# A change to a kernel

A Trainium2 kernel in Tile. Each change is traced through the code before it is run; then its result is given, and at the end why.

## The kernel

This version passes the check below. Parts that the changes do not touch are left out, as marked.

~~~python
import math
from contextlib import ExitStack
import concourse.bass as bass
import concourse.tile as tile
from concourse import mybir
from concourse.masks import make_identity
from concourse._compat import with_exitstack
F32 = mybir.dt.float32
BF16 = mybir.dt.bfloat16
F16 = mybir.dt.float16
F8 = mybir.dt.float8e4
I32 = mybir.dt.int32
# ... lines 13 to 20 left out
G = 4
# ... lines 22 to 26 left out
EARLY = (6, 38)
MADE_AT = 64
FIRST_AT = 112
EARLY_AT = 250
def _edges_below(n, E, N):
    f = math.sqrt(min(n, N) / N)
    return E * f, Z_SIGMA * math.sqrt(E * f * (1.0 - f))
def _edges_between(lo, hi, E, N):
    p = math.sqrt(min(hi, N) / N) - math.sqrt(lo / N)
    return E * p + Z_SIGMA * math.sqrt(E * p * (1.0 - p))
# ... lines 37 to 48 left out
        pw = pp.tile([P, 1], F32, name="pw_f")
        nc.tensor.matmul(pw, ones, worst, start=True, stop=True)
        odd = fp.tile([P, 1], F32, name="odd")
        nc.vector.tensor_scalar(odd, pw, 1.0, None, op0=ALU.min)
# ... lines 53 to 64 left out
):
# ... lines 66 to 70 left out
    NT = (N + P - 1) // P
# ... lines 72 to 74 left out
    T = (E + P - 1) // P
# ... lines 76 to 81 left out
    EX = JR * P * P
# ... lines 83 to 111 left out
    k_of = [math.ceil(_edges_between(lo, hi, E, N) / P) for lo, hi in zip(first_of, first_of[1:])]
# ... lines 113 to 144 left out
    with tc.tile_pool(name="pads", bufs=1) as pp:
# ... lines 146 to 178 left out
    LOOKS = ((0, 13), (13, 25), (25, 37), (37, NT))
# ... lines 180 to 186 left out
    at = 0
    for g0, g1 in g_of:
        m_at.append(at)
        at += g1 - g0 + 1
# ... lines 191 to 197 left out
    def bank(pool, tag, name, shape=None, bufs=None):
        t = pool.tile([P, FH], F32, tag=one_tag.get(id(pool), tag), name=name, **({"bufs": bufs} if bufs else {}))
        if shape is None:
            return t
        n = math.prod(shape)
# ... lines 203 to 283 left out
    def build_narrow(d, keys, pool, psb, copies):
        sk, mk, r0 = keys
        work = []
        held = {}
        for v in range(WT2):
# ... lines 289 to 302 left out
            def run(v=v):
# ... lines 304 to 320 left out
                def look(n):
                    s0, s1 = LOOKS[n]
                    at = NW1 + len(LOOKS) * (d - H1) + n
                    many = pool.tile([P, 13, P], BF16, name="many", bufs=1)
                    nc.scalar.activation(many[:, : s1 - s0, :], A[:, s0:s1, :], AF.Relu,
                                         bias=less, accum_out=most[:, at : at + 1])
# ... lines 327 to 336 left out
    class Hub:
        def __init__(self, work=(), look=LOOK):
            self.look = look
            self.work, self.hot_at = [], []
            self.done = 0
# ... lines 342 to 351 left out
        def left(self):
            return len(self.work) - self.done
        def rest(self):
            at = set(self.hot_at[: self.hot])
            return [(None if i in at else w[0], w[1])
                    for i, w in enumerate(self.work) if i >= self.done]
        def advance(self, to):
            while self.done < min(to, len(self.work)):
                if self.work[self.done][0]:
                    self.passed += 1
                while self.hot < min(self.passed + self.look, len(self.hot_at)):
                    self.work[self.hot_at[self.hot]][0]()
                    self.hot += 1
                self.work[self.done][1]()
                self.done += 1
    def sums(pool, psg, table, F, srcT, keyT, jb, h, done, deep, hub, wait=0, counts=0, todo=None, rest=0,
# ... lines 368 to 374 left out
        before = hub.done
# ... lines 376 to 387 left out
        for g in range(g_of[h][0], NG):
            pg = bank(psg, "pg", "pg", (2 * F if wide else F + counts,))
            n = min(G, T - g * G)
            for k in range(n):
# ... lines 392 to 407 left out
                at = j - j0 + 1
                if at > wait:
                    hub.advance(before + math.ceil((len(hub.work) - before) * (at - wait)
# ... lines 411 to 421 left out
            for d in range(h, NT):
# ... lines 423 to 433 left out
                if g == g1:
                    todo.append(done(d, acc.pop(d)))
# ... lines 436 to 442 left out
    def dense(ss, block, rows, F, psd, done, extra=0, wide=False):
        hold = {}
        def run(s):
# ... lines 446 to 458 left out
            if s == ss[-1]:
                done(hold[0])
        return [lambda s=s: run(s) for s in ss]
    G2 = 2
    upto2 = ctx.enter_context(ExitStack())
    ahead = upto2.enter_context(tc.tile_pool(name="ahead", bufs=1, side="right"))
    xpool = upto2.enter_context(tc.tile_pool(name="xrows", bufs=3, side="right"))
    srcI = ahead.tile([P, T], I32, name="srcIf")
    same = ahead.tile([P, T], F32, name="samef")
# ... lines 468 to 471 left out
        t = xpool.tile([P, G2, FH], F32, name="X2").rearrange("p a b -> p (a b)")
# ... lines 473 to 510 left out
    layer1 = ctx.enter_context(ExitStack())
# ... lines 512 to 532 left out
    with ExitStack() as pro:
# ... lines 534 to 787 left out
        for d in range(H1, NT):
            last = d == NT - 1
            ends = (g_of[d][0] * G * P, EX if last else (g_of[d][1] + 1) * G * P,
                    offs[b_of[d][0]], EX if last else offs[b_of[d][1] + 1])
            for k in range(4):
                nc.gpsimd.memset(lim[:, k, d : d + 1], float(ends[k]))
        for g in range(NT // LG):
# ... lines 795 to 800 left out
            made.advance(part0 * (g + 1) // (NT // LG))
# ... lines 802 to 809 left out
    with ExitStack() as on:
# ... lines 811 to 868 left out
    layer1.close()
# ... lines 870 to 957 left out
    with tc.tile_pool(name="fl2c", bufs=1) as ck, ExitStack() as late:
        pst = psm = late.enter_context(tc.tile_pool(name="pst2", bufs=3, space=PSUM))
        one_tag[id(pst)] = "pw"
        psd = late.enter_context(tc.tile_pool(name="psd2", bufs=2, space=PSUM))
        psb = late.enter_context(tc.tile_pool(name="psb2", bufs=2, space=PSUM))
        psr = late.enter_context(tc.tile_pool(name="psr2", bufs=1, space=PSUM))
# ... lines 964 to 972 left out
        xmore = late.enter_context(tc.tile_pool(name="xrows2", bufs=3))
# ... lines 974 to 1014 left out
        wk = late.enter_context(tc.tile_pool(name="fl2", bufs=2))
        top = late.enter_context(ExitStack())
# ... lines 1017 to 1053 left out
                t = wk.tile([P, FH], F32, name="tot", bufs=4)
                nc.gpsimd.indirect_dma_start(
                    out=t, out_offset=None, in_=rows2[0 : run_at[b] + n_of[b], :],
                    in_offset=bass.IndirectOffsetOnAxis(ap=rows_of[b][:, d : d + 1], axis=0),
                )
                tots.append(t)
            th = wk.tile([P, 2 * KI, P], F32, name="th2", bufs=2)
            nc.scalar.dma_start(th, tab_t[d].rearrange("p (k n) -> p k n", n=P))
            return tots, th
        def done2(d):
            tots, th = totals(d)
            for _ in range(6):
                yield
            hm = tots[0]
            for t in tots[1:]:
                nc.vector.tensor_tensor(hm, hm, t, op=ALU.max)
            yield
            pt = bank(pst, "pt", "pt_hTf", (KH, P))
            for j in range(KH):
                nc.tensor.transpose(pt[:, j, :], hm[:, j * P : (j + 1) * P], ident)
            yield
            hT = wk.tile([P, KH, P], F32, name="hTf")
            nc.scalar.copy(hT, pt)
            yield
            pm = bank(psm, "pm", "pm_prf")
            for k in range(KI):
                nc.tensor.matmul(pm, th[:, k, :], usA[:, k, :], start=(k == 0), stop=False)
            yield
            for k in range(KI):
                nc.tensor.matmul(pm, th[:, KI + k, :], usB[:, k, :], start=False, stop=False)
            yield
            for c in range(KH):
                nc.tensor.matmul(pm, hT[:, c, :], un[:, c, :], start=False, stop=(c == KH - 1))
                if c == 1:
                    yield
            yield
            yield
            yield
            r3 = early_pool[0].tile([P, 3 * FH], BF16, name="r3", bufs=2 * BATCH + 1)
            hi, mid, lo = (r3[:, i * FH : (i + 1) * FH] for i in range(3))
            nc.scalar.copy(hi, pm)
            yield
            yield
            if d < H3:
                add3(d, pm)
            pr = wk.tile([P, FH], F32, name="prf")
            nc.vector.tensor_sub(pr, pm, hi)
            yield
            nc.scalar.copy(mid, pr)
            yield
            yield
            nc.vector.tensor_sub(lo, pr, mid)
            nc.sync.dma_start(tab_r[d * P : (d + 1) * P, :], r3)
            if EARLY[0] <= d < EARLY[1]:
                ready.append((d, r3))
                if len(ready) == BATCH or d == EARLY[0]:
                    early_products()
            yield
        BATCH = 4
        ready = []
        early = Hub()
        early_pool = []
        summed = []
        def take_sums():
            while summed:
                add3(*summed.pop(0))
        def early_products():
            batch = dict(ready)
            ss = sorted(batch)
            ready.clear()
            for d in range(H3):
                got = {}
                def load(d=d, got=got):
                    got[0] = early_pool[0].tile([P, BATCH, P], F8, name="ae", bufs=LOOK + 3)
                    nc.sync.dma_start(got[0][:, : len(ss), :].bitcast(BF16),
                                      tab_a[d, :, ss[0] : ss[-1] + 1, :])
                work = dense(ss, lambda s, got=got: got[0][:, s - ss[0], :],
                             lambda s: batch[s], FH, psd, lambda v, d=d: summed.append((d, v)))
                def then(w):
                    take_sums()
                    w()
                early.add([(load, work[0])] + [lambda w=w, i=i: then(w) if i == 1 else w()
# ... lines 1136 to 1141 stand in the diff
            for ds in (range(H1, H3), range(H3, H4))
        )
        hub = Hub(first + rest, 12)
        def step(put, held, st, row):
            nc.vector.scalar_tensor_tensor(put, held, st, row, op0=ALU.mult, op1=ALU.max)
        def stored(b, r0, rows):
            n = rows.shape[1]
            nc.sync.dma_start(
                runs[b][r0 * P : (r0 + n) * P, :].rearrange("(g p) f -> p g f", p=P), rows)
        tiles, begun2 = [], 0
        ends = []
        now = []
        at = 0
        for b in reversed(range(NB)):
            tb = BLOCKS[b]
            t0 = offs[b] // P
            run = psr.tile([P, FH], F32, name="run")
            for s0 in range(0, tb, G2):
                X = (xmore if at // G2 % 2 else xpool).tile([P, G2, FH], F32, name="X2")
                for k in range(G2):
                    t = t0 + s0 + k
                    nc.gpsimd.indirect_dma_start(
                        out=X[:, k, :], out_offset=None, in_=tab_p,
                        in_offset=bass.IndirectOffsetOnAxis(ap=srcI[:, t : t + 1], axis=0),
                    )
                    row, st = X[:, k, :], same[:, t : t + 1]
                    if s0 + G2 >= tb:
                        step(row, X[:, 0, :] if k else run, st, row)
                        if k:
                            stored(b, s0 // 2, X)
                    elif k == 0 and s0:
                        step(run, run, st, row)
                    elif k:
                        held = run if s0 else X[:, 0, :]
                        if s0 == 0:
                            step(run, held, st, row)
                        step(X[:, 0, :], row, st, held)
                        if s0:
                            step(run, run, st, row)
                        stored(b, s0 // 2, X[:, :1, :])
                    at += 1
                    if at > 8:
                        next(steps, None)
                        if todo and next(todo[0], 0) == 0:
                            todo.pop(0)
                    if at == MADE_AT:
                        for _ in steps:
                            pass
                        top.close()
                        early_pool.append(
                            top.enter_context(tc.tile_pool(name="early3", bufs=1)))
                    if at <= EARLY_AT:
                        hub.advance(math.ceil(len(first) * max(0, at - 16) / (EARLY_AT - 16)))
                    else:
                        hub.advance(len(first) + math.ceil(
                            len(rest) * (at - EARLY_AT) / (T - 100 - EARLY_AT)))
                    early.advance(early.done + math.ceil(early.left() / 40))
                    if s0 + k > 2 and ends and next(ends[0], 0) == 0:
                        ends.pop(0)
                        tiles += [d for d in reversed(range(NT)) if b_of[d][0] == last_b]
                    if tiles and not ends and begun2 < NT * (at - FIRST_AT) / (T - 20 - FIRST_AT):
                        now.append(done2(tiles.pop(0)))
                        begun2 += 1
                    for g in list(now):
                        if next(g, 0) == 0:
                            now.remove(g)
            end = carry(b, X[:, 1, :])
            next(end)
            ends.append(end)
            last_b = b
        for _ in end:
            pass
        tiles += [d for d in reversed(range(NT)) if b_of[d][0] == 0]
        while tiles or now:
            if tiles and len(now) < 2:
                now.append(done2(tiles.pop(0)))
            for g in list(now):
                if next(g, 0) == 0:
                    now.remove(g)
        for f in copies:
# ... lines 1222 to 1227 stand in the diff
    upto2.close()
    def stream(pool, chunks):
        got = {}
        where = {(d, s): i for i, (d, s0, s1) in enumerate(chunks) for s in range(s0, s1)}
        def load(i):
            if i >= len(chunks):
                return
            d, s0, s1 = chunks[i]
            got[i] = pool.tile([P, 7, P], F8, name="ac", bufs=5)
            t = got[i][:, : s1 - s0, :]
            nc.scalar.dma_start(t.bitcast(BF16), tab_a[d, :, s0:s1, :])
        for i in range(4):
            load(i)
        def block(d, s):
            i = where[d, s]
            if s == chunks[i][1]:
                load(i + 4)
            return got[i][:, s - chunks[i][1], :]
        return block
    def resident(pool, table, F, s0, s1):
        zt = pool.tile([P, s1 - s0, 3 * F], BF16, name=f"zt{s0}", bufs=1)
        nc.sync.dma_start(zt, table[s0 * P : s1 * P, :].rearrange("(c p) f -> p c f", p=P))
        return {s: zt[:, s - s0, :] for s in range(s0, s1)}
    with ExitStack() as on:
        psd = on.enter_context(tc.tile_pool(name="psd3", bufs=2, space=PSUM))
        psg = on.enter_context(tc.tile_pool(name="psg3", bufs=3, space=PSUM))
        psm = on.enter_context(tc.tile_pool(name="psm3", bufs=2, space=PSUM))
        zk = on.enter_context(tc.tile_pool(name="fz4", bufs=1))
        Z4 = {}
        z4_kept = ((13, 20), (20, 27), (27, 34), (34, 41), (41, 45))
        z4_late = ((0, 7), (7, 13), (45, NT))
        for s0, s1 in z4_kept:
            zt = zk.tile([P, s1 - s0, 3 * FO], BF16, name=f"zt{s0}", bufs=1)
            Z4.update({s: zt[:, s - s0, :] for s in range(s0, s1)})
        with tc.tile_pool(name="fl3", bufs=2) as wk:
            def done3(d, acc):
                q = wk.tile([P, FH], F32, name="q", bufs=2)
                if d < H3:
                    nc.vector.tensor_add(q, acc, acc3[d])
                    nc.vector.scalar_tensor_tensor(q, q, rgcn[:, d : d + 1], qrow,
                                                   op0=ALU.mult, op1=ALU.add)
                else:
                    if d in Z3:
                        z = Z3[d]
                    else:
                        z = wk.tile([P, 3 * FH], BF16, name="zown", bufs=2)
                        nc.sync.dma_start(z, tab_r[d * P : (d + 1) * P, :])
                        yield 1
                        yield 1
                        yield 1
                    own = bank(psm, "pm", "pm_own")
                    for part in range(3):
                        nc.tensor.matmul(own, ident_b, z[:, part * FH : (part + 1) * FH],
                                         start=(part == 0), stop=(part == 2))
                    yield 1
                    nc.vector.tensor_add(acc, acc, own)
                    nc.vector.scalar_tensor_tensor(q, acc, rgcn[:, d : d + 1], qrow,
                                                   op0=ALU.mult, op1=ALU.add)
                q3 = Z4[d] if d in Z4 else wk.tile([P, 3 * FO], BF16, name="q3")
                parts(q[:, FO:], FO, q3)
                nc.sync.dma_start(tab_s[d * P : (d + 1) * P, :], q3)
                nc.sync.dma_start(xq[d * P : (d + 1) * P, :], q[:, :FO])
                yield 1
            late = ((EARLY[1], 44), (44, NT), (0, EARLY[0]))
            Z3 = {}
            for s0, s1 in late:
                Z3.update(resident(wk, tab_r, FH, s0, s1))
            block = stream(wk, [(d, s0, s1) for d in range(H3) for s0, s1 in late])
            todo = []
            work = []
            for d in range(H3):
                work += dense([s for s0, s1 in late for s in range(s0, s1)], lambda s, d=d: block(d, s), lambda s: Z3[s], FH, psd,
                              lambda acc, d=d: todo.append(done3(d, acc)))
            sums(wk, psg, tab_r, FH, srcE, keyE, jb, H3, done3, 11, Hub(work), wait=14, todo=todo)
        settle(zk, on.enter_context(tc.tile_pool(name="flp", bufs=1, space=PSUM)))
        with tc.tile_pool(name="fl4", bufs=2) as wk:
            def done4(d, acc):
                n = P if d < NFULL else NREM
                xr = wk.tile([P, FI], F32, name="xr4", bufs=3)
                nc.scalar.dma_start(xr[:n, :], x[d * P : d * P + n, :])
# ... lines 1308 to 1332 left out
            hub.advance(2 * nk)
# ... lines 1334 to 1338 left out
def general_path(
    ctx: ExitStack,
# ... lines 1341 to 1360 left out
):
# ... lines 1362 to 1366 left out
    NT = (N + P - 1) // P
    NFULL = N // P
    NREM = N - NFULL * P
    T = (E + P - 1) // P
# ... lines 1371 to 1403 left out
    before = const.tile([P, P], F32, name="before")
    nc.vector.tensor_scalar(before, diff, 0.0, None, op0=ALU.is_gt)
# ... lines 1406 to 1409 left out
    same = const.tile([P, T], F32, name="same")
# ... lines 1411 to 1418 left out
    with tc.tile_pool(name="edges", bufs=1) as ep:
# ... lines 1420 to 1440 left out
        pw = psh.tile([P, 1], F32, tag="ph", name="pw")
        nc.tensor.matmul(pw, ones, nwrong, start=True, stop=True)
        passF = ep.tile([P, 1], F32, name="passF")
        nc.vector.tensor_scalar(passF, pw, 1.0, float(KEY_BITS), op0=ALU.min, op1=ALU.mult)
# ... lines 1445 to 1449 left out
        with tc.tile_pool(name="sort", bufs=1) as sp:
# ... lines 1451 to 1517 left out
    with tc.tile_pool(name="cm", bufs=1) as cp:
# ... lines 1519 to 1560 left out
    gather1 = ctx.enter_context(ExitStack())
    x1p = gather1.enter_context(tc.tile_pool(name="x1", bufs=4))
    hpool = gather1.enter_context(tc.tile_pool(name="hp", bufs=2))
    with tc.tile_pool(name="ln", bufs=3) as lp:
# ... lines 1565 to 1625 left out
    def carry(last, run, F, op):
        with tc.tile_pool(name="carry", bufs=1) as cp:
# ... lines 1628 to 1659 left out
    def total(pool, run, i, F, bufs=6):
        t = pool.tile([P, F], F32, name="tot", bufs=bufs)
# ... lines 1662 to 1676 left out
    def self_part():
        with tc.tile_pool(name="self", bufs=2) as sp:
# ... lines 1679 to 1697 left out
    def weight_products():
        with tc.tile_pool(name="wt", bufs=1) as wp:
# ... lines 1700 to 1760 left out
    def node_rows():
        with tc.tile_pool(name="nr", bufs=1) as np_:
# ... lines 1763 to 1804 left out
    gather1.close()
    node_rows()
    with tc.tile_pool(name="l1", bufs=2) as wk:
# ... lines 1808 to 1832 left out
    with tc.tile_pool(name="x2", bufs=6) as xp:
        aggregate(xp, tab_hp, run_h, FH, 2, ALU.max)
    with tc.tile_pool(name="l2", bufs=2) as wk:
# ... lines 1836 to 1844 left out
    with tc.tile_pool(name="x3", bufs=6) as xp:
        aggregate(xp, tab_pr, run_h, FH, 2, ALU.add)
    with tc.tile_pool(name="l3", bufs=3) as wk:
# ... lines 1848 to 1858 left out
    with tc.tile_pool(name="x4", bufs=6) as xp:
        aggregate(xp, tab_q, run_i, FO, 4, ALU.add)
    with tc.tile_pool(name="l4", bufs=3) as wk:
# ... lines 1862 to 1894 left out
~~~

## The check

Each version is built for the chip and then run in the instruction-level simulator with its race detector on. The run must end, and the outputs must be finite and agree with the reference within bounds. A version can fail by a data race, a semaphore race, a deadlock, NaN or inf, wrong values, a read of memory that it has not written, or a refusal by the build. The simulator fills memory that was never written with NaN and refuses most reads of bytes that still belong to an earlier tile. Tile gives a tile its slot at its first write; tiles of one tag take their slots in the order in which the code first writes them, while other ready work may be reordered; a deadlock over slots is found when the kernel is built.

## Change 1, to the kernel above

~~~diff
--- before.py
+++ after.py
@@ -1136,6 +1136,8 @@
                                                for i, w in enumerate(work[1:])])
         todo = [chains(), node_rows(wk, psm)]
         steps = products2(wpool)
+        in_order = late.enter_context(ExitStack())
+        in_order.enter_context(tc.manual_schedule(engines={mybir.EngineType.DVE, mybir.EngineType.Activation, mybir.EngineType.PE}))
         copies = []
         first, rest = (
             [w for d in ds for w in build_narrow(d, (skR, mkR, RB1), wk, psb, copies)]
@@ -1222,6 +1224,7 @@
             f()
         early.advance(len(early.work))
         take_sums()
+        in_order.close()
         nc.vector.tensor_scalar(most[:, :NW1], most[:, :NW1], less, None, op0=ALU.add)
         nc.vector.tensor_reduce(bad[:, 3:4], most, AX.X, ALU.max)
         nc.vector.tensor_scalar(bad[:, 3:4], bad[:, 3:4], 0.0, None, op0=ALU.is_gt)
~~~

### Trace

1. The diff has two hunks.
   - Hunk 1, after `steps = products2(wpool)`: opens `tc.manual_schedule(engines={DVE, Activation, PE})` on a new ExitStack nested in `late`. It adds no operand, buffer, bank, tag, shape or index, and acts on the emission order of three engines.
   - Hunk 2, after `take_sums()`: closes that stack before the `most` / `bad` arithmetic.

2. What is pinned? `products2`, `chains` and `node_rows` are advanced or drained by `next(steps, None)`, `next(todo[0], 0)` and `for _ in steps`, all after the entry. If generators, as those calls suggest, their instructions fall inside the region; their bodies are left out. GpSimd and Sync stay free, so the X gathers, `tots` gathers, `stored` writes and `r3` stores are still chosen by readiness. `nc.scalar.dma_start(th, ...)` sits on Activation and becomes pinned.

3. Data and semaphores: could fixed order remove a wait? No access moves in the source, and Tile still derives every dependency and wait from tile history, so races, stale reads and changed values have no source here. Values are the same operations on the same tiles.

4. The real question is slots. In code order, a tile's first write must not need a release whose last accessor comes later on a pinned engine, behind work that itself waits for that write. First `psd` (2 banks). A chain's end does `summed.append((d, v))`; the next chain's `work[0]` takes the second bank, and `then(w) if i == 1` runs `take_sums()` at `work[2]`. Chain n is freed before chain n+2 starts.

5. That needs at least three blocks per batch. EARLY = (6, 38) gives 32 tiles, descending: 37..34 first, 9..6 last, eight batches of BATCH = 4. `d == EARLY[0]` fires when the list already holds 4. `take_sums()` after the final `early.advance` takes the last sum. This closes.

6. `psr`, one bank, `run`: the block's last `step(row, X[:, 0, :] if k else run, ...)` reads it before the next block's `step(run, held, ...)` writes. Both are DVE, in code order, so the single slot turns over.

7. `ae` has LOOK+3 slots; its loads are on Sync, unpinned, and Hub issues them LOOK hot items ahead. `r3` has 2*BATCH+1 = 9 slots, readers at most a batch or two behind. Neither holds a pinned engine in a visible cycle.

8. `th2` has 2 slots. A `done2` loads at step 0, yields six times, takes the max, transposes at about step 7, copies hT at 8, and reads the second half of th at 10. A third start within about ten steps places its th DMA on Activation ahead of the first tile's hT copy. Is that a cycle? With starts at consecutive trips, PE order is pt1, pt2, then pm1 with pt3; the shared tag "pw" has 3 banks. pt3 waits for pt1's copy, the copy waits behind th3, and th3 waits for the th matmuls behind pt3. That would be a deadlock.

9. Do starts bunch so? They are paced by `begun2 < NT * (at - FIRST_AT) / (T - 20 - FIRST_AT)`, one per several trips if T is several times NT. Only `not ends` holds them back, during a carry, whose length is left out. A carry lasting one or two intervals yields two quick starts, the previous one being past step 10 by then. Three would need a longer stall or a late first carry. NT, T and BLOCKS are not printed, so this stays possible and unproved.

10. The tail loop has `len(now) < 2`, so it opens no third tile itself: th1, th2, pt1, pt2, then pm1, and pm2 after hT copy 1 frees a bank. Two slots suffice in strict order.

11. `hTf` and `prf` have 2 slots and short lives; pm lives from about step 9 to 19, so two pm and one pt fit 3 banks at the paced rate. `tot` with 4 slots is written by unpinned GpSimd.

12. `top.close()` at MADE_AT = 64 follows draining `steps`, so the earlier users precede the `early3` tiles in code order. `in_order.close()` runs while the pools of `late` are still open.

13. Forecast: races, wrong values and unwritten reads have no source. The riskiest place is the pinned th load with two slots; the pacing on `begun2` and the tail's `len(now) < 2` keep it closed on the likely numbers. The failure left over is a slot deadlock at build. A pass is somewhat likelier.

Verdict before the run: it passes the check (chance of passing: 60 in 100).

### Result

The version deadlocked.

~~~text
DeadlockException: Deadlock detected!
Tile ae_21057 (needed by I-21058, InstDMACopy from kernel.py::1128) is waiting for a slot of tag 'ae' (without tag= or offset=, a tile's tag is its name) of pool 'early3' (bufs=7); all of that tag's slots are held by ae_20949, ae_20951, ae_20953, ae_20955, ae_20957, ae_20992, ae_21023.
Tile th2_20701 (needed by I-20702, InstDMACopy from kernel.py::1061) is waiting for a slot of tag 'th2' (without tag= or offset=, a tile's tag is its name) of pool 'fl2' (bufs=2); all of that tag's slots are held by th2_20674, th2_20690.
Tile pt_hTf_20775 (needed by I-20776, InstMatmult from kernel.py::1073) is waiting for a slot of tag 'pw' of pool 'pst2' (bufs=3); all of that tag's slots are held by pm_prf_20770, pt_hTf_20746, pt_hTf_20759.
Tile tot_21129 (needed by I-21132, InstDMACopy from kernel.py::1055) is waiting for a slot of tag 'tot' (without tag= or offset=, a tile's tag is its name) of pool 'fl2' (bufs=4); all of that tag's slots are held by tot_20697, tot_20709, tot_20728, tot_20916.
Tile X2_21084 (needed by I-21087, InstDMACopy from kernel.py::1165) is waiting for a slot of tag 'X2' (without tag= or offset=, a tile's tag is its name) of pool 'xrows' (bufs=3); all of that tag's slots are held by X2_20893, X2_20944, X2_21018.
Tile X2_21115 (needed by I-21118, InstDMACopy from kernel.py::1165) is waiting for a slot of tag 'X2' (without tag= or offset=, a tile's tag is its name) of pool 'xrows2' (bufs=3); all of that tag's slots are held by X2_20922, X2_20987, X2_21052.
If the tiles on a line above must be live at the same time, raise bufs= for their tag or give some of them another tag.
  line 1894, in kernel: with tile.TileContext(nc) as tc:
~~~

## Trying a fix

Step 8 found it: th2_20701 waits on th2_20674 and th2_20690, and pt_hTf_20775 waits on three "pw" banks, with Activation and PE pinned. Starts must stay at two in the main loop; tiles thereby moved to the tail need `early` advanced there, or pinned `r3` writes may starve.

~~~diff
--- before.py
+++ after.py
@@ -1202,5 +1202,5 @@
                         ends.pop(0)
                         tiles += [d for d in reversed(range(NT)) if b_of[d][0] == last_b]
-                    if tiles and not ends and begun2 < NT * (at - FIRST_AT) / (T - 20 - FIRST_AT):
+                    if tiles and not ends and len(now) < 2 and begun2 < NT * (at - FIRST_AT) / (T - 20 - FIRST_AT):
                         now.append(done2(tiles.pop(0)))
                         begun2 += 1
@@ -1216,4 +1216,5 @@
         tiles += [d for d in reversed(range(NT)) if b_of[d][0] == 0]
         while tiles or now:
+            early.advance(early.done + math.ceil(early.left() / 40))
             if tiles and len(now) < 2:
                 now.append(done2(tiles.pop(0)))
~~~

With two `done2` generators alive, a third `th2` load is emitted only after the first generator's matmuls, and two generators hold at most two "pw" banks. More tiles may reach the tail; advancing `early` there lets the nine `r3` slots turn over. No space is added. The left-out `carry`, `chains` and `build_narrow` may hide another pinned cycle, so a pass is likely but not sure. Chance of passing: 68 in 100.

The patched version passed the check.

The run confirms that the build now orders all instructions and the check passes; the patched version was not run on a chip. The patch cures the fault and keeps all three engines pinned, giving up a third live `done2`. "Starts must stay at two" is too strong: a long enough minimum gap between starts should break this cycle too. The try's claim that two generators hold at most two `pw` banks is false: the message, read with the PE order of step 8, shows the first tile alone holding two, `pt_hTf_20746` and `pm_prf_20770`, so two tiles can fill all three banks. The cap works because no third `th2` load then stands ahead of their hT copies on Activation. The `early.advance` line in the tail was not tested alone, so its need is unproven.

## Why change 1 failed

The deciding rule comes from the code and the message: an engine held to code order cannot run a slot's releasing instruction past one that itself waits for a slot. With the new `manual_schedule`, Activation holds a `pw` release behind a wait for `th2`, and PE holds the `th2` release behind a wait for `pw`. Before the change Activation was free to run the hT copy first.

On a chip. The build stops while the instructions are being ordered, so no program exists and nothing reaches a chip.

The trace in hindsight. Step 8 derived the reported cycle; step 9 set it aside with "one per several trips", and step 13 rested on that. `begun2 < NT * (at - FIRST_AT) / (T - 20 - FIRST_AT)` is a cumulative quota, not a spacing. `tiles` starts empty and is filled only after a block's carry, while `at` keeps rising, so owed starts are paid one per trip. Step 9's "Only `not ends` holds them back" is therefore false: an empty `tiles` holds them back too. Step 9 named "a late first carry" and left it "possible and unproved", and its "two quick starts" was assumed, not computed. In the failing version nothing printed limits the main loop to two live tiles; `len(now) < 2` stands only in the tail loop. The patched version puts that test in both.

Step 8's "within about ten steps" is too loose. Counting calls of `done2` from 0, the hT copy is call 8, the second half of `th` call 10 and the transpose call 7. The third tile's `th` load precedes the first tile's hT copy only if it starts at most seven trips after it. Its transpose precedes the first tile's second half only if it starts at most two trips after, since at three the first tile is advanced first. Step 11's "at the paced rate" has the same flaw as step 9, and `pm` is last read at call 17, not about 19. Step 7's "at most a batch or two behind" leaves out the tail: the failing version does not advance `early` there, so readers still queued are emitted only after that loop. Whether that could fill the nine `r3` slots depends on block sizes that are not printed. Step 10 on the tail holds.

To carry over. When engines are pinned to code order over interleaved generators, look for a minimum spacing between starts or a cap on live generators, not an average quota, and test the slots of each tag against a burst of consecutive starts.
